# A change to a kernel

A Trainium2 kernel in raw Bass for eight cores. Each change is traced through the code before it is run; then its result is given, and at the end why.

## The inputs

From the reference program:

~~~python
kernel_name = 'mk_conv_seq_d1_conv_nhwc64_785c9d'
~~~

The reference program's inputs, by name, type and shape, before any split over the cores:

~~~text
x: float32 [2, 256, 64, 64]
L0_conv_spiral_eye: float32 [4096, 4096]
L0_conv_despiral_eye: float32 [4096, 4096]
L0_conv_despiral_r_eye: float32 [4096, 4096]
L0_conv_ln_gamma: float32 [256]
L0_conv_ln_beta: float32 [256]
L0_conv_m1_in_proj: float32 [256, 1024]
L0_conv_m1_conv_w: float32 [512, 4]
L0_conv_m1_conv_b: float32 [512]
L0_conv_m1_x_proj: float32 [512, 48]
L0_conv_m1_dt_w: float32 [16, 512]
L0_conv_m1_dt_b: float32 [512]
L0_conv_m1_A_log: float32 [512, 16]
L0_conv_m1_D: float32 [512]
L0_conv_m1_out_proj: float32 [512, 256]
L0_conv_m2_in_proj: float32 [256, 1024]
L0_conv_m2_conv_w: float32 [512, 4]
L0_conv_m2_conv_b: float32 [512]
L0_conv_m2_x_proj: float32 [512, 48]
L0_conv_m2_dt_w: float32 [16, 512]
L0_conv_m2_dt_b: float32 [512]
L0_conv_m2_A_log: float32 [512, 16]
L0_conv_m2_D: float32 [512]
L0_conv_m2_out_proj: float32 [512, 256]
L0_conv_conv_w: float32 [256, 512]
L0_conv_conv_b: float32 [256]
~~~

## The kernel

This version passes the check below. Parts that the changes do not touch are left out, as marked.

~~~python
from contextlib import ExitStack
import concourse.bass as bass
from concourse import mybir
F32 = mybir.dt.float32
BF16 = mybir.dt.bfloat16
I32 = mybir.dt.int32
ALU = mybir.AluOpType
ACT = mybir.ActivationFunctionType
CORES = 8
P = 128
BATCH, DIM, L = 2, 256, 4096
DIRS = 2
SHARES = CORES // BATCH
LO = L // SHARES
DIN, DS, DTR, TAPS = 512, 16, 16, 4
T = 512
NCH = L // T
KD = DIM // P
KI = DIN // P
NT = L // P
NTO = LO // P
NEYE = NT + DIRS * NTO
UNITS = DIRS * NCH
TC = T // P
PAD = TAPS - 1
EPS = 1e-5
SP_CLIP = 40.0
W = 2 * DS
LAG = 2
RING = 5
HALVES = 2
KH = KI // HALVES
PAIRS = DS // 2
STEPS_PER_UNIT = HALVES * PAIRS
BLOCKS = 4
B_RING, C_RING = 2, 3
X_RING = 4
PIECES = 4
PIECE = NT // PIECES
FIND_RING, COUNT_RING = PIECES, 2
EARLY_TILES = 8
EARLY_RING = 16
C_LAG = 2
GATE_AFTER = 7
SILU_AFTER = 5
FLAG_UNIT = UNITS - 1
STEPS = {0: [("x0", 1), ("x1", 1)], 1: [("x2", 1), ("x3", 1)], 2: [("c0", 1)], 3: [("c1", 1)],
         4: [("c2", 1), ("t2", -1), ("t3", -1)], 5: [("c3", 1), ("z0", 0)], 6: [("z1", 0), ("z2", 0)], 7: [("proj", 1)],
         8: [("d0", 1), ("d1", 1)], 10: [("z3", 0)], 11: [("o0", -1)], 12: [("o1", -1)], 13: [("d2", 1), ("d3", 1)],
         15: [("t0", 0), ("t1", 0)]}
MAKE = (2, 0, 9, 0)
LATE_MAKE = (0, 0, 9, 0)
GRAB = (0, 1, 0, 9)
SOFT_AT = {(8, 0): (0, 0), (8, 1): (0, 1), (8, 2): (1, 0), (8, 3): (1, 1), (9, 0): (2, 0), (9, 1): (2, 1),
           (13, 0): (0, 2), (13, 1): (0, 3), (13, 2): (1, 2), (13, 3): (1, 3), (14, 0): (2, 2), (14, 1): (2, 3)}
STEP_SIZES = {9: (0, 1), 14: (2, 3)}
SUMS_AT = {(9, 2): (0, 0, 0), (9, 3): (0, 0, 1), (1, 2): (-1, 1, 0), (1, 3): (-1, 1, 1)}
POOL_TWO = (1, 5, 9, 13)
GATHER_UNITS = 6
def vector_blocks(g):
    n, s = divmod(g, STEPS_PER_UNIT)
    return BLOCKS - 2 if n >= GATHER_UNITS and s in POOL_TWO else BLOCKS - 1
def find_steps():
    at = {EARLY_TILES: 1, EARLY_TILES + 1: 3, EARLY_TILES + 2: 5, EARLY_TILES + 3: 7}
    for i in range(EARLY_TILES + 4, NT):
        n, slot = divmod(i - EARLY_TILES - 2, 4)
        at[i] = n * STEPS_PER_UNIT + (3, 7, 11, 15)[slot]
    for i in range(NT, NEYE):
        n, half = divmod(i - NT, 2)
        at[i] = (n + GATHER_UNITS) * STEPS_PER_UNIT + (7, 15)[half]
    return at
FIND_AT = find_steps()
GATHER_LATER, MOMENTS_LATER, NORM_LATER = 2, 3, 4
TURN_AT = {i: (i // TC - 2) * STEPS_PER_UNIT + (12, 12, 15, 15)[i % TC] for i in range(EARLY_TILES, NT)}
COUNT_STEPS = [n * STEPS_PER_UNIT + s for n in range(UNITS) for s in range(STEPS_PER_UNIT)
               if n >= GATHER_UNITS or s % 2 == 0][:NEYE * PIECES]
COUNT_AT = {g: p for p, g in enumerate(COUNT_STEPS)}
FIND_RELOAD, COUNT_RELOAD = 3, 4
def slot_of(p):
    return p % EARLY_RING if p < PIECES * EARLY_TILES else p % FIND_RING
def before(p):
    return max((o for o in range(p) if slot_of(o) == slot_of(p)), default=None)
def turns(p):
    return sum(slot_of(o) == slot_of(p) for o in range(p + 1))
def block_products(kind, n):
    return [(kind + str(j), n) for j in range(KI)]
TAIL = [("t2", UNITS - 1), ("t3", UNITS - 1), ("o0", UNITS - 1), ("o1", UNITS - 1)]
class Plan:
    def __init__(self, again):
        self.again = again
        first = (block_products("x", 0) + block_products("c", 0) + [("proj", 0)] + block_products("d", 0))
        if not again:
            first = ([("f", 0), ("f", 1), ("f", 2), ("n", 0), ("f", 3), ("n", 1), ("n", 2), ("n", 3)]
                     + block_products("x", 0) + [("f", 4), ("c0", 0), ("c1", 0), ("f", 5), ("c2", 0), ("c3", 0), ("n", 4),
                                                 ("proj", 0), ("n", 5), ("f", 6)] + block_products("d", 0)
                     + [("f", 7), ("n", 6), ("n", 7)])
        self.first = first
        self.products = first + [p for n in range(UNITS) for s in range(STEPS_PER_UNIT) for p in self.step(n, s)] + TAIL
        self.index = {p: i for i, p in enumerate(self.products)}
    def step(self, n, s):
        g = n * STEPS_PER_UNIT + s
        mine = []
        if not self.again:
            mine += [("f", i) for i, at in FIND_AT.items() if at == g and s in (7, 15)]
        mine += [(kind, n + later) for kind, later in STEPS.get(s, []) if 0 <= n + later < UNITS]
        if not self.again:
            mine += [("f", i) for i, at in FIND_AT.items() if at == g and s not in (7, 15)]
            mine += [("n", i) for i, at in TURN_AT.items() if at == g]
            if n == 0 and s in (11, 12):
                mine += [("w" + str(k), s - 11) for k in range(KI)]
            if n == FLAG_UNIT and s == 6:
                mine.append(("flag", 0))
        return mine
class Carve:
    def __init__(self, arena):
        self.arena, self.at = arena, 0
    def take(self, n):
        a = self.arena[:, self.at:self.at + n]
        self.at += n
        assert self.at <= self.arena.shape[1], (self.at, self.arena.shape)
        return a
class Layout:
    def __init__(self, arena):
# ... lines 124 to 143 left out
        self.x_in_words = c.take(2 * KD * T)
        self.x_in = [self.x_in_words[:, b * KD * T:(b + 1) * KD * T].rearrange("p (k n) -> p k n", k=KD) for b in range(2)]
        self.x_pre = c.take(KI * (T + PAD)).rearrange("p (k n) -> p k n", k=KI)
        self.xs = [c.take(KI * T).rearrange("p (k n) -> p k n", k=KI) for _ in range(2)]
        self.zs = [c.take(KI * T).rearrange("p (k n) -> p k n", k=KI) for _ in range(2)]
        self.y_tok = c.take(TC * KH * P).rearrange("p (q n) -> p q n", q=TC)
        self.delta = [c.take(KI * T).rearrange("p (k n) -> p k n", k=KI) for _ in range(2)]
        self.u = c.take(KI * T).rearrange("p (k n) -> p k n", k=KI)
        self.b_bc = [c.take(2 * T) for _ in range(B_RING)]
        self.c_bc = [c.take(2 * T) for _ in range(C_RING)]
        self.proj = c.take(T)
        self.state = [c.take(DS * KI).rearrange("p (s k) -> p s k", s=DS) for _ in range(DIRS)]
        late = c.take(TC * DIM + KI * T)
        self.res = late[:, 0:TC * DIM].rearrange("p (q n) -> p q n", q=TC)
        self.yg = late[:, TC * DIM:].rearrange("p (k n) -> p k n", k=KI)
# ... lines 159 to 182 left out
    def __init__(self, lay, sem, name):
        self.lay = lay
        self.x_ld, self.z_ld, self.proj_ld = sem(name + "w_x_ld"), sem(name + "w_z_ld"), sem(name + "w_proj_ld")
    def load_x(self, queue, t, d):
        queue.dma_start(self.lay.w_in[:, :, 0:DIN], t["in_proj"][d][:, :, 0:DIN]).then_inc(self.x_ld, 16)
    def load_z(self, queue, t, d):
        queue.dma_start(self.lay.w_in[:, :, DIN:], t["in_proj"][d][:, :, DIN:]).then_inc(self.z_ld, 16)
    def load_projections(self, queue, t, d):
        lay = self.lay
        queue.dma_start(lay.w_proj[:, :, 0:W], t["x_proj"][d][:, :, DTR:]).then_inc(self.proj_ld, 16)
        queue.dma_start(lay.w_proj[:, :, W:], t["x_proj"][d][:, :, 0:DTR]).then_inc(self.proj_ld, 16)
        queue.dma_start(lay.w_dt[W:W + DTR], t["dt_w"][d]).then_inc(self.proj_ld, 16)
def build(nc, t):
    with ExitStack() as ctx:
        def sem(name):
            return ctx.enter_context(nc.semaphore(name))
        def psum(name, shape):
            return ctx.enter_context(nc.psum_tensor(name, shape, F32))
        y_ps = psum("y_ps", [P, 2, T])
        da_ps = psum("da_ps", [P, BLOCKS, T])
        g_ps = psum("g_ps", [P, 2, T])
        words = 54 * 1024 - 512 + 300
        arena = ctx.enter_context(nc.sbuf_tensor("arena", [P, words], F32))
        xt_scr = nc.dram_tensor("xt_scr", (NCH, P, KD * T), F32).ap()
        tok_scr = nc.dram_tensor("tok_scr", (DIRS * L, DIM), F32).ap()
        bc_scr = nc.dram_tensor("bc_scr", (UNITS, W, T), F32).ap()
        rows = ctx.enter_context(nc.sbuf_tensor("rows", [P, NEYE], I32))
        perm = ctx.enter_context(nc.sbuf_tensor("perm", [1, 2], I32))
        lay = Layout(arena)
# ... lines 212 to 216 left out
def dense_prologue(nc, t, arena, lay, y_ps, g_ps, xt_scr, perm, sem):
# ... lines 218 to 230 left out
    with nc.Block() as block:
# ... lines 232 to 249 left out
            def normed_transposes(i):
                pe.wait_ge(xn_done, i + 1)
                if i:
                    pe.wait_ge(tr_used, KD * i)
                for h in range(KD):
                    m = nc.tensor.transpose(g_ps[:, 0, h * P:(h + 1) * P], xn[:, i % 2, h * P:(h + 1) * P], ident)
                m.then_inc(tr_done, 1)
# ... lines 257 to 286 left out
        def _(act):
            def take_transposes(i):
                ch, q = divmod(i, TC)
                act.wait_ge(tr_done, i + 1)
                if q == 0 and ch:
                    act.wait_ge(xt_out, 16 * ch)
                for h in range(KD):
                    nc.scalar.activation(xtf[:, h, q * P:(q + 1) * P], g_ps[:, 0, h * P:(h + 1) * P], ACT.Identity,
                                         bias=gb[:, KD + h:KD + h + 1], scale=gb[:, h:h + 1]).then_inc(tr_used, 1)
            gathered = act.value_load(perm[0:1, 0:1], min_val=0, max_val=1)
            with act.If(gathered == 0):
                nc.scalar.preload_act_table_set("natural_log_exp_and_others")
                for i in range(NT):
# ... lines 300 to 302 left out
                    nc.scalar.activation(rstd[:, i % 2:i % 2 + 1], lnv[:, i % 2:i % 2 + 1], ACT.Exp,
                                         scale=-0.5).then_inc(rstd_done, 1)
                    if i:
                        take_transposes(i - 1)
                take_transposes(NT - 1)
def scan_phase(nc, t, lay, y_ps, da_ps, g_ps, xt_scr, tok_scr, bc_scr, rows, perm, got_ld, all_sems, again):
    name = "again_" if again else ""
    def sem(of):
        return all_sems(name + of)
    def once(of):
        return None if again else all_sems(of)
    plan = Plan(again)
    index = plan.index
    ident, hb, x_in, x_pre, xs, zs = lay.ident, lay.hb, lay.x_in, lay.x_pre, lay.xs, lay.zs
    delta, u, y_tok, yg, res, proj, state = lay.delta, lay.u, lay.y_tok, lay.yg, lay.res, lay.proj, lay.state
    b_bc, c_bc, a_neg = lay.b_bc, lay.c_bc, lay.a_neg
    conv_w = [a[:, 0:KI * TAPS].rearrange("p (k a) -> p k a", k=KI) for a in lay.small]
    conv_b = [a[:, KI * TAPS:KI * (TAPS + 1)] for a in lay.small]
    dt_b = [a[:, KI * (TAPS + 1):KI * (TAPS + 2)] for a in lay.small]
    d_skip = [a[:, KI * (TAPS + 2):KI * (TAPS + 3)] for a in lay.small]
    a_log = [a[:, KI * (TAPS + 3):] for a in lay.small]
# ... lines 324 to 337 left out
    made, taken, skipped = sem("made"), sem("taken"), sem("skipped")
    silu_x_done, silu_z_done = sem("silu_x_done"), sem("silu_z_done")
    bc_out, b_ld, c_ld = sem("bc_out"), [sem(f"b_ld{i}") for i in range(B_RING)], [sem(f"c_ld{i}") for i in range(C_RING)]
    soft, delta_ready, u_ready = sem("soft"), sem("delta_ready"), sem("u_ready")
    bu_ready, da_ready, scanned = sem("bu_ready"), sem("da_ready"), sem("scanned")
    saved, hc_vector, hc_pool, summed, gated = sem("saved"), sem("hc_vector"), sem("hc_pool"), sem("summed"), sem("gated")
    res_out, y_out, carried = sem("res_out"), sem("y_out"), sem("carried")
    W_PROJ_LOADS = 16 * 3
    SOFTS = 3 * KI
    LAST0 = NCH - 1
    def took(kind, n):
        return index[kind, n] + 1
    def vector_times_c(g, b):
        return sum(vector_blocks(o) for o in range(g)) + min(b + 1, vector_blocks(g))
    def saves(g):
        return sum(2 if vector_blocks(o) == BLOCKS - 2 else 3 for o in range(g + 1))
    def state_of(g, b):
        n, s = divmod(g, STEPS_PER_UNIT)
        half, pair = divmod(s, PAIRS)
        return state[n // NCH], 2 * pair + b // 2, KH * half + b % 2
    def from_scratch(n):
        return again or n >= NCH
    def eye_source(p):
        i, h = divmod(p, PIECES)
        if i < NT:
            return t["spiral"][i][:, PIECE * h:PIECE * (h + 1), :]
        d, r = divmod(i - NT, NTO)
        half, h = divmod(h, PIECES // 2)
        return t["despiral"][r, 2 * d + half][:, PIECE * h:PIECE * (h + 1), :]
    def load_eye(queue, p):
        o = before(p)
        if o is not None:
            queue.wait_ge(made, index["f", o // PIECES] + 1)
        queue.dma_start(lay.eye[slot_of(p)].rearrange("p (b n) -> p b n", b=PIECE),
                        eye_source(p)).then_inc(eye_ld[slot_of(p)], 16)
    def load_count(queue, p):
        if p >= COUNT_RING:
            queue.wait_ge(counted, p - COUNT_RING + 1)
        else:
            for o in range(EARLY_TILES):
                if slot_of(PIECES * o) == FIND_RING:
                    queue.wait_ge(made, index["f", o] + 1)
        queue.dma_start(lay.counts[p % COUNT_RING].rearrange("p (b n) -> p b n", b=PIECE),
                        eye_source(p)).then_inc(count_ld[p % COUNT_RING], 16)
    def sync_program(sp):
        if not again:
            sp.dma_start(lay.consts, t["consts"][:, 0:9]).then_inc(const_ld, 16)
            sp.dma_start(lay.places, t["consts"][:, 9:]).then_inc(const_ld, 16)
            for p in range(2 * PIECES):
                load_eye(sp, p)
            sp.dma_start(lay.ident, t["ident"]).then_inc(ident_ld, 16)
            sp.dma_start(lay.gb, t["ln"]).then_inc(gb_ld, 16)
            for d in range(DIRS):
                sp.dma_start(lay.small[d], t["small"][d]).then_inc(small_ld, 16)
            for p in range(2 * PIECES, 3 * PIECES):
                load_eye(sp, p)
            weights.load_x(sp, t, 0)
            for p in range(3 * PIECES, 5 * PIECES):
                load_eye(sp, p)
            weights.load_projections(sp, t, 0)
            for p in range(5 * PIECES, (EARLY_TILES + 1) * PIECES):
                load_eye(sp, p)
            weights.load_z(sp, t, 0)
            for d in range(DIRS):
                sp.dma_start(lay.op_t[d], t["out_proj"][d]).then_inc(fold_ld, 16)
                sp.dma_start(lay.cw_t[d], t["conv_w"][d]).then_inc(fold_ld, 16)
            for p in range(COUNT_RING):
                load_count(sp, p)
        else:
            weights.load_x(sp, t, 0)
            weights.load_z(sp, t, 0)
            weights.load_projections(sp, t, 0)
            for b in range(2):
                sp.dma_start(x_in[b], xt_scr[b].rearrange("p (k n) -> p k n", k=KD)).then_inc(x_ld[b], 16)
        for g in range(UNITS * STEPS_PER_UNIT):
            n, s = divmod(g, STEPS_PER_UNIT)
            first = 2 * (s % PAIRS)
            if s == 0:
                sp.wait_ge(bc_out, 16 * (n + 1))
            if g >= B_RING:
                sp.wait_ge(bu_ready, g - B_RING + 1)
            sp.dma_start(b_bc[g % B_RING], bc_scr[n, first:first + 2].rearrange("(o s) t -> o (s t)", o=1).to_broadcast([P, 2 * T])
                         ).then_inc(b_ld[g % B_RING], 16)
            if g >= C_RING:
                sp.wait_ge(hc_pool, g - C_RING + 1)
                sp.wait_ge(hc_vector, vector_times_c(g - C_RING, BLOCKS))
            sp.dma_start(c_bc[g % C_RING], bc_scr[n, DS + first:DS + first + 2].rearrange("(o s) t -> o (s t)", o=1)
                         .to_broadcast([P, 2 * T])).then_inc(c_ld[g % C_RING], 16)
            if not again:
                for i in range(EARLY_TILES, NEYE - 1):
                    if FIND_AT[i] + FIND_RELOAD == g:
                        for h in range(PIECES):
                            load_eye(sp, PIECES * (i + 1) + h)
                p = COUNT_AT.get(g - COUNT_RELOAD)
                if p is not None and p + COUNT_RING < NEYE * PIECES:
                    load_count(sp, p + COUNT_RING)
    def tensor_program(pe):
        def make(kind, n):
            at = index[kind, n]
            bank = g_ps[:, at % 2]
            if at >= 2:
                pe.wait_ge(taken, at - 1)
                was, m = plan.products[at - 2]
                if was[0] == "d":
                    pe.wait_ge(delta_ready, KI * m + int(was[1]) + 1)
            if kind == "f":
                for b in range(NT):
# ... lines 445 to 447 left out
                    if b % PIECE == 0:
                        pe.wait_ge(eye_ld[slot_of(p)], 16 * turns(p))
                    c = b % PIECE
                    high = lay.eye[slot_of(p)][:, c * P:(c + 1) * P].bitcast(BF16)[:, 1::2]
# ... lines 452 to 523 left out
        def sums_at(q, k):
            return y_ps[:, q // 2, (q % 2 * KH + k) * P:(q % 2 * KH + k + 1) * P]
        def sum_block(g, b):
            if b < vector_blocks(g):
                pe.wait_ge(hc_vector, vector_times_c(g, b))
            elif b == vector_blocks(g):
                pe.wait_ge(hc_pool, g + 1)
            last = g % PAIRS == PAIRS - 1 and b // KH == 1
            for q in range(TC):
                m = nc.tensor.matmul(sums_at(q, b % KH), hb[g % RING][:, b, q * P:(q + 1) * P], ident,
                                     is_transpose=True, start=False, stop=last, skip_group_check=True)
            if b == BLOCKS - 1:
                m.then_inc(summed, 1)
        def skips(n, half):
            if n == 0 and half == 0:
                pe.wait_ge(cleared, 1)
            pe.wait_ge(silu_x_done, n + 1)
            for q in range(TC):
                if n or half:
                    pe.wait_ge(y_out, 2 * (HALVES * n + half - 1) + q // 2 + 1)
                for k in range(KH):
                    at = KH * half + k
                    m = nc.tensor.matmul(sums_at(q, k), xs[n % 2][:, at, q * P:(q + 1) * P], lay.skip_diag[n // NCH][:, at],
                                         start=(k == 0 and q % 2 == 0), stop=False, skip_group_check=True)
            m.then_inc(skipped, 1)
        for p in plan.first:
            make(*p)
        for n in range(UNITS):
            for s in range(STEPS_PER_UNIT):
                todo = plan.step(n, s)
                g = n * STEPS_PER_UNIT + s
                for b in range(BLOCKS):
                    for _ in range((LATE_MAKE if s in (10, 15) else MAKE)[b]):
                        if todo:
                            make(*todo.pop(0))
                    if s % PAIRS == LAG and b == 0:
                        skips(n, s // PAIRS)
                    if g >= LAG:
                        sum_block(g - LAG, b)
# ... lines 563 to 568 left out
    def scalar_program(act):
        def take(kind, n):
# ... lines 571 to 574 left out
            if kind == "c0" and n >= 2:
                act.wait_ge(u_ready, HALVES * (n - 1))
                act.wait_ge(skipped, HALVES * (n - 1))
            if kind[0] == "z" and n >= 2:
                act.wait_ge(gated, KI * (n - 2) + int(kind[1]) + 1)
# ... lines 580 to 620 left out
            elif kind[0] == "z":
                a = nc.scalar.activation(zs[n % 2][:, int(kind[1])], bank, ACT.Copy)
            elif kind == "proj":
                a = nc.scalar.activation(proj[0:W + DTR], bank[0:W + DTR], ACT.Copy)
            elif kind[0] == "d":
                j = int(kind[1])
                if n >= 2:
                    act.wait_ge(u_ready, HALVES * (n - 1))
                a = nc.scalar.activation(delta[n % 2][:, j], bank, ACT.Relu, scale=-1.0,
                                         bias=lay.clip_dt[n // NCH][:, j:j + 1])
            elif kind[0] == "t":
                a = nc.scalar.activation(yg[:, int(kind[1])], bank, ACT.Copy)
            else:
                i = int(kind[1])
                a = nc.scalar.activation(res[:, 2 * i:2 * i + 2].rearrange("p q n -> p (q n)"), bank, ACT.Copy)
            a.then_inc(taken, 1)
        def after(kind, n):
            if kind == "proj":
                act.wait_ge(taken, took("proj", n))
                act.dma_start(bc_scr[n], proj[0:W]).then_inc(bc_out, 16)
            elif kind == "o1":
                act.wait_ge(taken, took("o1", n))
                act.dma_start(tok_scr[n * T:(n + 1) * T].rearrange("(q p) n -> p q n", p=P), res).then_inc(res_out, 16)
            elif kind == "n" and n % TC == TC - 1:
                act.wait_ge(taken, took("n", n))
                m = n // TC
                act.dma_start(xt_scr[m], x_in[m % 2].rearrange("p k n -> p (k n)")).then_inc(xt_out, 16)
            elif kind == "x3" and n == LAST0:
                weights.load_x(act, t, 1)
            elif kind == "d3" and n == LAST0:
                weights.load_projections(act, t, 1)
            elif kind == "z3":
                if n + 2 < UNITS and from_scratch(n + 2):
                    m = n + 2
                    if not again:
                        act.wait_ge(xt_out, 16 * NCH)
                    act.dma_start(x_in[m % 2], xt_scr[m if m < NCH else UNITS - 1 - m].rearrange("p (k n) -> p k n", k=KD)
                                  ).then_inc(x_ld[m % 2], 16)
                if n == LAST0:
                    weights.load_z(act, t, 1)
        def count(p):
            act.wait_ge(count_ld[p % COUNT_RING], 16 * (p // COUNT_RING + 1))
            nc.scalar.activation(lay.counts[p % COUNT_RING], lay.counts[p % COUNT_RING], ACT.Exp, scale=-3e38,
                                 accum_out=lay.zeros[:, p:p + 1]).then_inc(counted, 1)
        def normalise(i):
            at = slice(i % X_RING, i % X_RING + 1)
            act.wait_ge(mv_done, i + 1)
            if i >= X_RING:
                act.wait_ge(xn_done, i - X_RING + 1)
            nc.scalar.activation(lay.lnv[:, at], lay.mv[:, i % X_RING, 1:2], ACT.Ln, bias=lay.eps).then_inc(ln_done, 1)
            nc.scalar.activation(lay.neg_mean[:, at], lay.mv[:, i % X_RING, 0:1], ACT.Copy, scale=-1.0).then_inc(neg_done, 1)
            act.wait_ge(ln_done, i + 1)
            nc.scalar.activation(lay.rstd[:, at], lay.lnv[:, at], ACT.Exp, scale=-0.5).then_inc(rstd_done, 1)
            act.wait_ge(neg_done, i + 1)
            act.wait_ge(rstd_done, i + 1)
            nc.scalar.activation(lay.shift[:, at], lay.neg_mean[:, at], ACT.Copy, scale=lay.rstd[:, at]).then_inc(shift_done, 1)
            act.wait_ge(shift_done, i + 1)
            nc.scalar.activation(lay.x_tok[:, i % X_RING], lay.x_tok[:, i % X_RING], ACT.Identity, scale=lay.rstd[:, at],
                                 bias=lay.shift[:, at]).then_inc(xn_done, 1)
        def save_banks(g, b, blocks):
            where, st, k = state_of(g, b)
            act.wait_ge(hc_vector, vector_times_c(g, b + blocks - 1))
            nc.scalar.activation(where[:, st, k:k + blocks], da_ps[:, b:b + blocks, T - 1], ACT.Copy).then_inc(saved, 1)
        def save_buffers(g, b):
            where, st, k = state_of(g, b)
            blocks = BLOCKS - b
            act.wait_ge(scanned, BLOCKS * (g + 1))
            nc.scalar.activation(where[:, st, k:k + blocks], hb[g % RING][:, b:, T - 1], ACT.Copy).then_inc(saved, 1)
        def save_low(g):
            save_banks(g, 0, 2)
        def save_high(g):
            save_buffers(g, vector_blocks(g))
            if vector_blocks(g) == BLOCKS - 1:
                save_banks(g, 2, 1)
        def take_sums(n, half, i):
            act.wait_ge(summed, n * STEPS_PER_UNIT + PAIRS * (half + 1))
            if half and i == 0:
                act.wait_ge(made, took("t1", n))
            elif n and i == 0:
                act.wait_ge(made, took("t3", n - 1))
            nc.scalar.activation(y_tok[:, 2 * i:2 * i + 2].rearrange("p q n -> p (q n)"), y_ps[:, i],
                                 ACT.Copy).then_inc(y_out, 1)
        def silu_x(n):
            act.wait_ge(taken, took("c3", n))
            nc.scalar.activation(xs[n % 2], xs[n % 2], ACT.Silu).then_inc(silu_x_done, 1)
        def silu_z(n):
            act.wait_ge(taken, took("z3", n))
            nc.scalar.activation(zs[n % 2], zs[n % 2], ACT.Silu).then_inc(silu_z_done, 1)
        def softplus(f, j, n):
            block = delta[n % 2][:, j]
            if f == 1:
                act.wait_ge(taken, took("d" + str(j), n))
                nc.scalar.activation(block, block, ACT.Exp, scale=-1.0, bias=lay.clip).then_inc(soft, 1)
            else:
                act.wait_ge(soft, 2 * (KI * n + j // 2 * 2) + j % 2 + 1)
                nc.scalar.activation(block, block, ACT.Ln, bias=1.0).then_inc(soft, 1)
        def taps_on_diagonals(d):
            for k in range(KI):
                for a in range(TAPS):
                    m = nc.scalar.activation(lay.conv_diag[:, k, a], ident, ACT.Copy, scale=conv_w[d][:, k, a:a + 1])
            m.then_inc(diag_ready, 1)
        def softplus_pair(n, j):
            for of in (j, j + 1):
                take("d" + str(of), n)
                after("d" + str(of), n)
            for f in (1, 2):
                for of in (j, j + 1):
                    softplus(f, of, n)
# ... lines 729 to 779 left out
            silu_x(0)
            nc.scalar.preload_act_table_set("natural_log_exp_and_others")
            take("proj", 0)
            after("proj", 0)
            softplus_pair(0, 0)
            softplus_pair(0, 2)
        for n in range(UNITS):
            front = n + 1 < UNITS
            for s in range(STEPS_PER_UNIT):
                todo = plan.step(n, s)
                g = n * STEPS_PER_UNIT + s
                if s % PAIRS == 0:
                    act.wait_ge(delta_ready, KI * n + KH * (s // PAIRS + 1))
                for b in range(BLOCKS):
                    if g and b == 0:
                        save_low(g - 1)
                    if g and b == 2:
                        save_high(g - 1)
                    if g and b % 2 == 0:
                        act.wait_ge(saved, saves(g - 2) + (1 if b == 0 else saves(g - 1) - saves(g - 2)))
                    if g and b < vector_blocks(g - 1):
                        act.wait_ge(hc_vector, vector_times_c(g - 1, b))
                    elif g:
                        act.wait_ge(scanned, BLOCKS * (g - 1) + b + 1)
                    _, st, k = state_of(g, b)
                    nc.scalar.activation(da_ps[:, b], delta[n % 2][:, k], ACT.Exp,
                                         scale=a_neg[n // NCH][:, k, st:st + 1]).then_inc(da_ready, 1)
                    if (s, b) in SUMS_AT:
                        back, half, i = SUMS_AT[s, b]
                        if n + back >= 0:
                            take_sums(n + back, half, i)
                    if front and (s, b) in SOFT_AT:
                        f, j = SOFT_AT[s, b]
                        if f == 0:
                            p = todo.pop(0)
                            assert p == ("d" + str(j), n + 1)
                            take(*p)
                            after(*p)
                        else:
                            softplus(f, j, n + 1)
                    for _ in range(GRAB[b]):
                        if not todo:
                            break
                        p = todo.pop(0)
                        take(*p)
                        after(*p)
                    if b == 1 and not again:
                        for i in range(EARLY_TILES, NT):
                            if FIND_AT[i] + NORM_LATER == g:
                                normalise(i)
                    if b == 2 and not again and g in COUNT_AT:
                        count(COUNT_AT[g])
                assert not todo
                if front and s == SILU_AFTER:
                    silu_x(n + 1)
                    if n:
                        silu_z(n - 1)
                    nc.scalar.preload_act_table_set("natural_log_exp_and_others")
                if n == LAST0 - 1 and s == SILU_AFTER + 1:
                    act.wait_ge(made, took("c3", LAST0))
                    taps_on_diagonals(1)
                if not front and s in (SILU_AFTER, SILU_AFTER + 5):
                    silu_z(UNITS - 2 if s == SILU_AFTER else UNITS - 1)
                    nc.scalar.preload_act_table_set("natural_log_exp_and_others")
                if not again and n == FLAG_UNIT and s == 4:
                    act.wait_ge(hit_ready, 1)
                    act.wait_ge(counted, NEYE * PIECES)
                    for d, tiles in enumerate((slice(0, NT), slice(NT, NEYE))):
                        size = (tiles.stop - tiles.start)
                        cells = slice(tiles.start * PIECES, tiles.stop * PIECES)
                        nc.scalar.activation(lay.hit[:, tiles], lay.hit[:, tiles], ACT.Identity, bias=lay.minus_one,
                                             accum_out=lay.misses[:, 2 * d:2 * d + 1]).then_inc(missed, 1)
                        nc.scalar.activation(lay.zeros[:, cells], lay.zeros[:, cells],
                                             ACT.Identity, bias=lay.minus_zeros,
                                             accum_out=lay.misses[:, 2 * d + 1:2 * d + 2]).then_inc(missed, 1)
        save_low(UNITS * STEPS_PER_UNIT - 1)
        save_high(UNITS * STEPS_PER_UNIT - 1)
        for i in range(2):
            take_sums(UNITS - 1, 1, i)
        for p in TAIL:
            take(*p)
            after(*p)
        act.wait_ge(res_out, 16 * UNITS)
    def gpsimd_program(pool):
        def times_c(g):
            first = vector_blocks(g)
            h = hb[g % RING][:, first:]
            pool.wait_ge(saved, saves(g))
            pool.wait_ge(c_ld[g % C_RING], 16 * (g // C_RING + 1))
            nc.gpsimd.tensor_tensor(h, h, c_bc[g % C_RING][:, T:].unsqueeze(1).to_broadcast([P, BLOCKS - first, T]),
                                    ALU.mult).then_inc(hc_pool, 1)
        def times_step(n, half):
            blocks = slice(KH * half, KH * (half + 1))
            pool.wait_ge(silu_x_done, n + 1)
            pool.wait_ge(delta_ready, KI * n + KH * (half + 1))
            if n:
                pool.wait_ge(bu_ready, (n - 1) * STEPS_PER_UNIT + PAIRS * (half + 1))
            nc.gpsimd.tensor_tensor(u[:, blocks], delta[n % 2][:, blocks], xs[n % 2][:, blocks], ALU.mult).then_inc(u_ready, 1)
        def gate(n, k):
            pool.wait_ge(taken, took(f"t{k}", n))
            pool.wait_ge(silu_z_done, n + 1)
            nc.gpsimd.tensor_tensor(yg[:, k], yg[:, k], zs[n % 2][:, k], ALU.mult).then_inc(gated, 1)
        def gather_x(i):
            pool.wait_ge(rows_ready, 2 * (i + 1))
            if i >= X_RING:
                pool.wait_ge(made, took("n", i - X_RING))
            pool.indirect_dma_start(lay.x_tok[:, i % X_RING], None, t["x_tok"],
                                    bass.IndirectOffsetOnAxis(ap=rows[:, i:i + 1], axis=0)).then_inc(x_got[i % X_RING], 16)
        def gather_value(i):
            pool.wait_ge(rows_ready, 2 * (i + 1))
            pool.indirect_dma_start(lay.vals[:, i:i + 1], None, t["eyes"].rearrange("i p (l o) -> (i p l) o", o=1),
                                    bass.IndirectOffsetOnAxis(ap=lay.offs[:, i:i + 1], axis=0),
                                    element_offset=i * P * L).then_inc(value_got, 16)
        if not again:
# ... lines 894 to 896 left out
            gather_x(EARLY_TILES - 1)
            pool.wait_ge(made, took("f", EARLY_TILES - 1))
        else:
            times_step(0, 0)
        for n in range(UNITS):
            for s in range(STEPS_PER_UNIT):
# ... lines 903 to 920 left out
                if not again:
# ... lines 922 to 928 left out
                    if n == FLAG_UNIT and s == 2:
                        pool.wait_ge(value_got, 16 * NEYE)
                        nc.gpsimd.tensor_scalar(lay.hit, lay.vals, 1.0, None, ALU.is_equal).then_inc(hit_ready, 1)
                    if n == FLAG_UNIT and s == 10:
                        pool.wait_ge(taken, took("flag", 0))
                        pool.wait_ge(fault_done, 1)
                        nc.gpsimd.tensor_scalar(perm[:, 0:2], lay.fault[0:1], 0.0, None, ALU.is_equal).then_inc(perm_set, 1)
        for g in range(UNITS * STEPS_PER_UNIT - C_LAG, UNITS * STEPS_PER_UNIT):
            times_c(g)
# ... lines 938 to 941 left out
                                        bass.IndirectOffsetOnAxis(ap=rows[:, NT + i:NT + i + 1], axis=0)
                                        ).then_inc(got_ld[i], 16)
    def vector_program(dve):
        def step_sizes(n, j, at):
            bank = g_ps[:, at % 2]
            dve.wait_ge(soft, 2 * (KI * n + j // 2 * 2) + 2 + j % 2 + 1)
            nc.vector.scalar_tensor_tensor(delta[n % 2][:, j], bank, dt_b[n // NCH][:, j:j + 1], delta[n % 2][:, j],
                                           ALU.add, ALU.max).then_inc(delta_ready, 1)
        def moments(i):
            dve.wait_ge(x_got[i % X_RING], 16 * (i // X_RING + 1))
            if i >= 2:
                dve.wait_ge(mv_done, i - 1)
            nc.vector.bn_stats(lay.stats[:, i % 2], lay.x_tok[:, i % X_RING]).then_inc(stat_done, 1)
            dve.wait_ge(stat_done, i + 1)
            if i >= X_RING:
                dve.wait_ge(xn_done, i - X_RING + 1)
            nc.vector.bn_aggr(lay.mv[:, i % X_RING], lay.stats[:, i % 2]).then_inc(mv_done, 1)
        def scan(g, b):
            where, st, k = state_of(g, b)
            if b == 0:
                dve.wait_ge(bu_ready, g + 1)
                if g >= STEPS_PER_UNIT:
                    dve.wait_ge(saved, saves(g - STEPS_PER_UNIT))
            dve.wait_ge(da_ready, BLOCKS * g + b + 1)
            h = da_ps[:, b] if b < vector_blocks(g) else hb[g % RING][:, b]
            nc.vector.tensor_tensor_scan(h, da_ps[:, b], hb[g % RING][:, b], where[:, st, k:k + 1],
                                         ALU.mult, ALU.add).then_inc(scanned, 1)
        def times_c(g, b):
            dve.wait_ge(c_ld[g % C_RING], 16 * (g // C_RING + 1))
            dve.wait_ge(scanned, BLOCKS * g + b + 1)
            nc.vector.tensor_tensor(hb[g % RING][:, b], da_ps[:, b], c_bc[g % C_RING][:, b // 2 * T:(b // 2 + 1) * T],
                                    ALU.mult).then_inc(hc_vector, 1)
# ... lines 974 to 1026 left out
        def _(sp):
            if not again:
                sync_program(sp)
            else:
                gathered = sp.value_load(perm[0:1, 0:1], min_val=0, max_val=1)
                with sp.If(gathered == 0):
                    sync_program(sp)
        @block.tensor
        def _(pe):
            if not again:
                tensor_program(pe)
            else:
                gathered = pe.value_load(perm[0:1, 0:1], min_val=0, max_val=1)
                with pe.If(gathered == 0):
                    tensor_program(pe)
        @block.scalar
        def _(act):
            if not again:
                scalar_program(act)
            else:
                gathered = act.value_load(perm[0:1, 0:1], min_val=0, max_val=1)
                with act.If(gathered == 0):
                    scalar_program(act)
        @block.gpsimd
        def _(pool):
            if not again:
                gpsimd_program(pool)
            else:
                gathered = pool.value_load(perm[0:1, 0:1], min_val=0, max_val=1)
                with pool.If(gathered == 0):
                    gpsimd_program(pool)
        @block.vector
        def _(dve):
            if not again:
                vector_program(dve)
            else:
                gathered = dve.value_load(perm[0:1, 0:1], min_val=0, max_val=1)
                with dve.If(gathered == 0):
                    vector_program(dve)
def epilogue(nc, t, arena, lay, y_ps, tok_scr, rows, perm, got_ld, sem):
# ... lines 1067 to 1071 left out
    NB = 4
# ... lines 1073 to 1094 left out
        def _(pool):
            gathered = pool.value_load(perm[0:1, 1:2], min_val=0, max_val=1)
            with pool.If(gathered == 1):
                for i in range(NTO):
                    at = NT + NTO + i
                    pool.indirect_dma_start(got[1][:, i], None, tok_scr,
                                            bass.IndirectOffsetOnAxis(ap=rows[:, at:at + 1], axis=0)
                                            ).then_inc(got_ld[i], 16)
        @block.scalar
        def _(act):
            for i in range(NTO):
                act.wait_ge(out_ready, i + 1)
                act.dma_start(t["out"][i * P:(i + 1) * P, :], out_sb[:, i]).then_inc(out_st, 16)
            act.wait_ge(out_st, 16 * NTO)
# ... lines 1109 to 1137 left out
def kernel(**inputs):
# ... lines 1139 to 1141 left out
    def blocks(a):
        return a.reshape(-1, P, a.shape[-1]).transpose(1, 0, 2)
    def both(f):
        return np.ascontiguousarray(np.stack([f("m1"), f("m2")]))
# ... lines 1146 to 1151 left out
    consts = np.concatenate([np.tile(np.array(fixed, np.float32), (P, 1)), L * lane[:, None], places.reshape(P, -1)], 1)
# ... lines 1153 to 1185 left out
    for k, a in cores[0].items():
        aps[k] = nc.dram_tensor(k + "_dram", a.shape, mybir.dt.from_np(a.dtype), kind="ExternalInput").ap()
    aps["out"] = nc.dram_tensor("out_dram", (LO, DIM), F32, kind="ExternalOutput").ap()
# ... lines 1189 to 1194 left out
~~~

## The check

Each version is built for the chip and then run in the instruction-level simulator with its race detector on. The run must end, and the outputs must be finite and agree with the reference within bounds. A version can fail by a data race, a semaphore race, a deadlock, NaN or inf, wrong values, a read of memory that it has not written, or a refusal by the build. The simulator fills memory that was never written with NaN and refuses most reads of bytes that still belong to an earlier tile.

## Change 1, to the kernel above

~~~diff
--- before.py
+++ after.py
@@ -37,9 +37,9 @@
 X_RING = 4
 PIECES = 4
 PIECE = NT // PIECES
-FIND_RING, COUNT_RING = PIECES, 2
+FIND_RING, COUNT_RING = PIECES, 3
 EARLY_TILES = 8
-EARLY_RING = 16
+EARLY_RING = FIND_RING + COUNT_RING + 10
 C_LAG = 2
 GATE_AFTER = 7
 SILU_AFTER = 5
@@ -50,7 +50,9 @@
          15: [("t0", 0), ("t1", 0)]}
 MAKE = (2, 0, 9, 0)
 LATE_MAKE = (0, 0, 9, 0)
-GRAB = (0, 1, 0, 9)
+LATE_STEPS = (10, 15)
+GRAB = (0, 0, 1, 9)
+GRAB_LATE = (1, 9, 0, 0)
 SOFT_AT = {(8, 0): (0, 0), (8, 1): (0, 1), (8, 2): (1, 0), (8, 3): (1, 1), (9, 0): (2, 0), (9, 1): (2, 1),
            (13, 0): (0, 2), (13, 1): (0, 3), (13, 2): (1, 2), (13, 3): (1, 3), (14, 0): (2, 2), (14, 1): (2, 3)}
 STEP_SIZES = {9: (0, 1), 14: (2, 3)}
@@ -71,11 +73,11 @@
     return at
 FIND_AT = find_steps()
 GATHER_LATER, MOMENTS_LATER, NORM_LATER = 2, 3, 4
-TURN_AT = {i: (i // TC - 2) * STEPS_PER_UNIT + (12, 12, 15, 15)[i % TC] for i in range(EARLY_TILES, NT)}
+TURN_AT = {i: (i // TC - 2) * STEPS_PER_UNIT + 12 for i in range(EARLY_TILES, NT)}
 COUNT_STEPS = [n * STEPS_PER_UNIT + s for n in range(UNITS) for s in range(STEPS_PER_UNIT)
                if n >= GATHER_UNITS or s % 2 == 0][:NEYE * PIECES]
 COUNT_AT = {g: p for p, g in enumerate(COUNT_STEPS)}
-FIND_RELOAD, COUNT_RELOAD = 3, 4
+FIND_RELOAD, COUNT_RELOAD = 3, 3
 def slot_of(p):
     return p % EARLY_RING if p < PIECES * EARLY_TILES else p % FIND_RING
 def before(p):
@@ -147,7 +149,8 @@
         self.xs = [c.take(KI * T).rearrange("p (k n) -> p k n", k=KI) for _ in range(2)]
         self.zs = [c.take(KI * T).rearrange("p (k n) -> p k n", k=KI) for _ in range(2)]
         self.y_tok = c.take(TC * KH * P).rearrange("p (q n) -> p q n", q=TC)
-        self.delta = [c.take(KI * T).rearrange("p (k n) -> p k n", k=KI) for _ in range(2)]
+        self.delta_low = c.take(KH * T).rearrange("p (k n) -> p k n", k=KH)
+        self.delta_high = [c.take(KH * T).rearrange("p (k n) -> p k n", k=KH) for _ in range(2)]
         self.u = c.take(KI * T).rearrange("p (k n) -> p k n", k=KI)
         self.b_bc = [c.take(2 * T) for _ in range(B_RING)]
         self.c_bc = [c.take(2 * T) for _ in range(C_RING)]
@@ -314,7 +317,7 @@
     plan = Plan(again)
     index = plan.index
     ident, hb, x_in, x_pre, xs, zs = lay.ident, lay.hb, lay.x_in, lay.x_pre, lay.xs, lay.zs
-    delta, u, y_tok, yg, res, proj, state = lay.delta, lay.u, lay.y_tok, lay.yg, lay.res, lay.proj, lay.state
+    u, y_tok, yg, res, proj, state = lay.u, lay.y_tok, lay.yg, lay.res, lay.proj, lay.state
     b_bc, c_bc, a_neg = lay.b_bc, lay.c_bc, lay.a_neg
     conv_w = [a[:, 0:KI * TAPS].rearrange("p (k a) -> p k a", k=KI) for a in lay.small]
     conv_b = [a[:, KI * TAPS:KI * (TAPS + 1)] for a in lay.small]
@@ -351,6 +354,10 @@
         return sum(vector_blocks(o) for o in range(g)) + min(b + 1, vector_blocks(g))
     def saves(g):
         return sum(2 if vector_blocks(o) == BLOCKS - 2 else 3 for o in range(g + 1))
+    def delta_half(n, half):
+        return lay.delta_high[n % 2] if half else lay.delta_low
+    def delta(n, j):
+        return delta_half(n, j // KH)[:, j % KH]
     def state_of(g, b):
         n, s = divmod(g, STEPS_PER_UNIT)
         half, pair = divmod(s, PAIRS)
@@ -374,9 +381,8 @@
         if p >= COUNT_RING:
             queue.wait_ge(counted, p - COUNT_RING + 1)
         else:
-            for o in range(EARLY_TILES):
-                if slot_of(PIECES * o) == FIND_RING:
-                    queue.wait_ge(made, index["f", o] + 1)
+            o = max(q for q in range(PIECES * EARLY_TILES) if slot_of(q) == FIND_RING + p)
+            queue.wait_ge(made, index["f", o // PIECES] + 1)
         queue.dma_start(lay.counts[p % COUNT_RING].rearrange("p (b n) -> p b n", b=PIECE),
                         eye_source(p)).then_inc(count_ld[p % COUNT_RING], 16)
     def sync_program(sp):
@@ -409,7 +415,7 @@
             weights.load_projections(sp, t, 0)
             for b in range(2):
                 sp.dma_start(x_in[b], xt_scr[b].rearrange("p (k n) -> p k n", k=KD)).then_inc(x_ld[b], 16)
-        for g in range(UNITS * STEPS_PER_UNIT):
+        def load_b(g):
             n, s = divmod(g, STEPS_PER_UNIT)
             first = 2 * (s % PAIRS)
             if s == 0:
@@ -418,11 +424,16 @@
                 sp.wait_ge(bu_ready, g - B_RING + 1)
             sp.dma_start(b_bc[g % B_RING], bc_scr[n, first:first + 2].rearrange("(o s) t -> o (s t)", o=1).to_broadcast([P, 2 * T])
                          ).then_inc(b_ld[g % B_RING], 16)
+        def load_c(g):
+            n, s = divmod(g, STEPS_PER_UNIT)
+            first = DS + 2 * (s % PAIRS)
             if g >= C_RING:
                 sp.wait_ge(hc_pool, g - C_RING + 1)
                 sp.wait_ge(hc_vector, vector_times_c(g - C_RING, BLOCKS))
-            sp.dma_start(c_bc[g % C_RING], bc_scr[n, DS + first:DS + first + 2].rearrange("(o s) t -> o (s t)", o=1)
+            sp.dma_start(c_bc[g % C_RING], bc_scr[n, first:first + 2].rearrange("(o s) t -> o (s t)", o=1)
                          .to_broadcast([P, 2 * T])).then_inc(c_ld[g % C_RING], 16)
+        for g in range(UNITS * STEPS_PER_UNIT):
+            load_b(g)
             if not again:
                 for i in range(EARLY_TILES, NEYE - 1):
                     if FIND_AT[i] + FIND_RELOAD == g:
@@ -431,6 +442,9 @@
                 p = COUNT_AT.get(g - COUNT_RELOAD)
                 if p is not None and p + COUNT_RING < NEYE * PIECES:
                     load_count(sp, p + COUNT_RING)
+            if g:
+                load_c(g - 1)
+        load_c(UNITS * STEPS_PER_UNIT - 1)
     def tensor_program(pe):
         def make(kind, n):
             at = index[kind, n]
@@ -553,7 +567,7 @@
                 todo = plan.step(n, s)
                 g = n * STEPS_PER_UNIT + s
                 for b in range(BLOCKS):
-                    for _ in range((LATE_MAKE if s in (10, 15) else MAKE)[b]):
+                    for _ in range((LATE_MAKE if s in LATE_STEPS else MAKE)[b]):
                         if todo:
                             make(*todo.pop(0))
                     if s % PAIRS == LAG and b == 0:
@@ -624,9 +638,12 @@
                 a = nc.scalar.activation(proj[0:W + DTR], bank[0:W + DTR], ACT.Copy)
             elif kind[0] == "d":
                 j = int(kind[1])
-                if n >= 2:
+                if n and j < KH:
+                    act.wait_ge(u_ready, HALVES * (n - 1) + 1)
+                    act.wait_ge(da_ready, BLOCKS * (STEPS_PER_UNIT * (n - 1) + PAIRS))
+                elif n >= 2:
                     act.wait_ge(u_ready, HALVES * (n - 1))
-                a = nc.scalar.activation(delta[n % 2][:, j], bank, ACT.Relu, scale=-1.0,
+                a = nc.scalar.activation(delta(n, j), bank, ACT.Relu, scale=-1.0,
                                          bias=lay.clip_dt[n // NCH][:, j:j + 1])
             elif kind[0] == "t":
                 a = nc.scalar.activation(yg[:, int(kind[1])], bank, ACT.Copy)
@@ -707,7 +724,7 @@
             act.wait_ge(taken, took("z3", n))
             nc.scalar.activation(zs[n % 2], zs[n % 2], ACT.Silu).then_inc(silu_z_done, 1)
         def softplus(f, j, n):
-            block = delta[n % 2][:, j]
+            block = delta(n, j)
             if f == 1:
                 act.wait_ge(taken, took("d" + str(j), n))
                 nc.scalar.activation(block, block, ACT.Exp, scale=-1.0, bias=lay.clip).then_inc(soft, 1)
@@ -783,10 +800,14 @@
             after("proj", 0)
             softplus_pair(0, 0)
             softplus_pair(0, 2)
+        late = []
         for n in range(UNITS):
             front = n + 1 < UNITS
             for s in range(STEPS_PER_UNIT):
                 todo = plan.step(n, s)
+                if s in LATE_STEPS:
+                    late, todo = todo, late
+                    assert not todo
                 g = n * STEPS_PER_UNIT + s
                 if s % PAIRS == 0:
                     act.wait_ge(delta_ready, KI * n + KH * (s // PAIRS + 1))
@@ -802,7 +823,7 @@
                     elif g:
                         act.wait_ge(scanned, BLOCKS * (g - 1) + b + 1)
                     _, st, k = state_of(g, b)
-                    nc.scalar.activation(da_ps[:, b], delta[n % 2][:, k], ACT.Exp,
+                    nc.scalar.activation(da_ps[:, b], delta(n, k), ACT.Exp,
                                          scale=a_neg[n // NCH][:, k, st:st + 1]).then_inc(da_ready, 1)
                     if (s, b) in SUMS_AT:
                         back, half, i = SUMS_AT[s, b]
@@ -817,17 +838,23 @@
                             after(*p)
                         else:
                             softplus(f, j, n + 1)
+                    for _ in range(GRAB_LATE[b]):
+                        if not late or s in LATE_STEPS:
+                            break
+                        p = late.pop(0)
+                        take(*p)
+                        after(*p)
                     for _ in range(GRAB[b]):
                         if not todo:
                             break
                         p = todo.pop(0)
                         take(*p)
                         after(*p)
-                    if b == 1 and not again:
+                    if b == 3 and not again:
                         for i in range(EARLY_TILES, NT):
                             if FIND_AT[i] + NORM_LATER == g:
                                 normalise(i)
-                    if b == 2 and not again and g in COUNT_AT:
+                    if b == 1 and not again and g in COUNT_AT:
                         count(COUNT_AT[g])
                 assert not todo
                 if front and s == SILU_AFTER:
@@ -852,6 +879,9 @@
                         nc.scalar.activation(lay.zeros[:, cells], lay.zeros[:, cells],
                                              ACT.Identity, bias=lay.minus_zeros,
                                              accum_out=lay.misses[:, 2 * d + 1:2 * d + 2]).then_inc(missed, 1)
+        for p in late:
+            take(*p)
+            after(*p)
         save_low(UNITS * STEPS_PER_UNIT - 1)
         save_high(UNITS * STEPS_PER_UNIT - 1)
         for i in range(2):
@@ -874,7 +904,7 @@
             pool.wait_ge(delta_ready, KI * n + KH * (half + 1))
             if n:
                 pool.wait_ge(bu_ready, (n - 1) * STEPS_PER_UNIT + PAIRS * (half + 1))
-            nc.gpsimd.tensor_tensor(u[:, blocks], delta[n % 2][:, blocks], xs[n % 2][:, blocks], ALU.mult).then_inc(u_ready, 1)
+            nc.gpsimd.tensor_tensor(u[:, blocks], delta_half(n, half), xs[n % 2][:, blocks], ALU.mult).then_inc(u_ready, 1)
         def gate(n, k):
             pool.wait_ge(taken, took(f"t{k}", n))
             pool.wait_ge(silu_z_done, n + 1)
@@ -945,7 +975,7 @@
         def step_sizes(n, j, at):
             bank = g_ps[:, at % 2]
             dve.wait_ge(soft, 2 * (KI * n + j // 2 * 2) + 2 + j % 2 + 1)
-            nc.vector.scalar_tensor_tensor(delta[n % 2][:, j], bank, dt_b[n // NCH][:, j:j + 1], delta[n % 2][:, j],
+            nc.vector.scalar_tensor_tensor(delta(n, j), bank, dt_b[n // NCH][:, j:j + 1], delta(n, j),
                                            ALU.add, ALU.max).then_inc(delta_ready, 1)
         def moments(i):
             dve.wait_ge(x_got[i % X_RING], 16 * (i // X_RING + 1))
~~~

### Trace

1. The hunks in order.
 - `COUNT_RING` goes 2 to 3 and `EARLY_RING` 16 to 17. This touches `lay.counts`, `lay.eye`, `count_ld` and `eye_ld`.
 - `LATE_STEPS = (10, 15)`, a new `GRAB` and `GRAB_LATE` change where the scalar queue takes products.
 - `TURN_AT` puts all four turns at step 12. `COUNT_RELOAD` goes 4 to 3.
 - `delta` (2 x 2048 words) becomes one `delta_low` (1024) and two `delta_high` (1024 each).
 - `delta(n, j)` and `delta_half` replace every printed use of the old list.
 - `load_count` gets a new first-trip wait.
 - The sync loop splits into `load_b(g)` and then `load_c(g - 1)`.
 - The d takes wait on `u_ready` and `da_ready`.
 - The scalar loop carries a `late` list, drained in the next step and after the last unit.
 - `normalise` moves to block 3 and `count` to block 1.

2. Ring slots. For p < 32 the slot is p % 17, and later p % 4. Does a count load overwrite an eye piece still in use? `load_count(0)` needs slot 4, whose early users are p = 4 and 21, so it waits for f5. Counts 1 and 2 take slots 5 and 6, last used by 22 and 23, also f5. Later pieces use slots 0 to 3 only. `before(32)` is 17 (f4) and `before(35)` is 20 (f5). f5 needs pieces 20 to 23, queued before 35, and no z weight. This closes by the `made` wait in `load_count`. How `Layout` places the slots is left out.

3. Space. `delta` shrinks from 4096 to 3072 words, and a third count piece is 8 x 128 = 1024 words. The printed growth is therefore zero net, and the full total cannot be formed from the printed lines.

4. `delta_low`, single-buffered. The question is whether `take("d0", n)` at (8,0) of unit n-1 overwrites values still being read. The scalar readers are the Exp blocks of steps 0 to 7, and the wait `da_ready >= BLOCKS * (16(n-1) + 8)` covers exactly those. For n = 1 that is 32, which step 7 reaches. The pool reader `times_step(n-1, 0)` is its increment number 2(n-1)+1, which is waited for. For n = 15 the values are 928 and 29. Steps 8 to 15 read columns 2 and 3, which are `delta_high[(n-1) % 2]`. This hazard closes.

5. `delta_high`. Unit 2 writes `delta_high[0]` after `u_ready >= 2`. Its Exp readers in unit 0 ended long before on the same queue, and later `da_ready` waits cover them. The SBUF and PSUM operands of `step_sizes` stay legal for the vector engine.

6. Sync order. Can `load_c(g-1)` wait behind something that needs it? `load_b(g)` waits for bu of step g-2. With a ring of five, that buffer needs the sums of step g-7, whose c load was issued earlier. At a unit boundary `load_b(16)` waits for `bc_out` 32, which follows proj of unit 1, taken at step 7 of unit 0. `load_c(15)` comes after that in time. No cycle appears in the printed lines; the bu issue lines are left out.

7. Turns. Tiles 12 to 15 are found at steps 11, 15, 19 and 23. `normalise(15)` runs at (27,3) and its turn is at step 28. The PE waits for `xn_done`, and nothing the scalar queue needs up to (27,3) follows that turn. `gather_x(16)` at step 29 waits for n12, made in step 28. These counts agree.

8. Step 15 deferral, with todo f, t0, t1. The PE makes f and t0 at b = 2, and t1 waits until f is taken, now at (0,0) of the next unit. Reaching that point needs products of step 15, whose bu needs the sums of step 10; the PE has already summed step 12. t0 and t1 are then taken at (0,1), and x0 and x1 at (0,2) and (0,3), so product order is kept. When the vector program first waits for f is left out, so that part stays open.

9. Step 10 deferral. `STEPS[10]` is `[("z3", 0)]`. In every unit, `if s in LATE_STEPS: late, todo = todo, late` leaves todo empty and late = [z3]. The late loop has `if not late or s in LATE_STEPS: break`, so nothing is taken during step 10. The take falls at (11,0). For units 0 to 14 the users include `silu_z(n - 1)` at step 5 of the next unit and the x_in load in `after`, which travels with the take. Those are fine.

10. The last unit, n = 15, has `front` false. At the end of s = 10 (`SILU_AFTER + 5`) the scalar queue runs `silu_z(UNITS - 1)`. Its first line is `act.wait_ge(taken, took("z3", n))`, that is, index of (z3, 15) plus 1. Can `taken` have that value? `take` increments it on the scalar engine, once per product and in plan order. The products before z3 have all been taken by the end of step 9 (d0 and d1 at (8,0) and (8,1) exist only for front units; proj likewise). So `taken` stands at index of (z3, 15), one short.

11. Could another increment supply the missing one? The take of z3 sits in `late` and is issued at s = 11, b = 0, later on the same queue. The wait blocks the sequence that holds the increment, and the Trainium skill's page on hangs names exactly this, an unsatisfiable semaphore wait. Before the change `GRAB[3] = 9` took z3 inside step 10, ahead of `silu_z`. The printed code has no other `taken` increment. The stop is certain on every schedule.

12. The tail drain `for p in late` holds t0 and t1 of unit 15 and keeps the order of `TAIL`, but it is never reached. The second `scan_phase` is not reached either.

13. Weighing. Buffers, rings and sync order close on the printed waits, and only the vector wait for f in step 8 is hidden. The scalar queue's wait on its own deferred take of z3 at unit 15, step 10, is met regardless of timing. The forecast is that the run stops there and is reported as a deadlock.

Verdict before the run: it deadlocks (chance of passing: 4 in 100).

### Result

The version deadlocked.

~~~text
DeadlockException: Deadlock detected!
simulate(): machine quiescent with 45 timeline(s) still parked — deadlock:
  core 0 I-11220: parked on SemWait { wait: SyncWait { sync_type: semaphore, id: 165, ant_name: Some("taken"), wait_mode: sem_ge_imm, wait_value: Some(449), wait_reg: None }, receive_overhead_ns: 29 }
  core 0 I-18313: parked on SemWait { wait: SyncWait { sync_type: semaphore, id: 165, ant_name: Some("taken"), wait_mode: sem_ge_imm, wait_value: Some(449), wait_reg: None }, receive_overhead_ns: 8 }
[cut]
~~~

## Trying a fix

Steps 10 and 11 of the trace found this. The message's 449 on `taken` is `took("z3", 15)`, since (z3, 15) has index 448. The second wait for 449 fits the PE's `make("o1", 14)`, index 450. The repair puts `silu_z(15)` after the deferred take at (11, 0).

~~~diff
--- before.py
+++ after.py
@@ -866,5 +866,5 @@
                     act.wait_ge(made, took("c3", LAST0))
                     taps_on_diagonals(1)
-                if not front and s in (SILU_AFTER, SILU_AFTER + 5):
+                if not front and s in (SILU_AFTER, SILU_AFTER + 6):
                     silu_z(UNITS - 2 if s == SILU_AFTER else UNITS - 1)
                     nc.scalar.preload_act_table_set("natural_log_exp_and_others")
~~~

In unit 15 `GRAB_LATE[0] = 1` takes z3 at (11, 0), so `taken` can reach 449 before `silu_z(15)` at the end of step 11. The gates of unit 15 wait for its t products, whose takes come after the loop, so the later Silu holds none of them back. No count or buffer changes. The run has met no race and no earlier stop in the rings and deferrals up to here; what remains is a second fault in the tail, part of which is left out, or wrong values, since the outputs were not compared. Chance of passing: 88 in 100.

The patched version passed the check.

The run confirms that waiting after the deferred take lets the scalar queue finish; the patched version was not run on a chip. The patch cures the fault and keeps every deferral of the change. It gives up the earlier place of the last Silu, which now also stands behind the work of step 11. No hunk of the change was tested alone.

## Why change 1 failed

Within one in-order instruction stream, a wait for a count must stand after the instruction that supplies it, unless another source can. This follows from the scalar queue's program order. Before the change, z3 was taken in step 10 and `silu_z(UNITS - 1)` ran at that step's end, so order alone protected the wait. A chip would hang too (not run): the wait precedes every remaining increment of `taken` on one in-order sequencer.

The trace in hindsight. The forecast was right and reached the real cause. Steps 9 to 11 decided it.

Step 11 is false in one detail: "Before the change `GRAB[3] = 9` took z3 inside step 10". The old tuple was `(0, 1, 0, 9)` and z3 was the only item of that step, so `GRAB[1] = 1` took it at block 1. Step 13 is false where it says that "only the vector wait for f in step 8 is hidden": the placing of the slots in step 2, the full total of words in step 3 and the bu lines of step 6 are left out too. Neither detail touches the cause.

Step 8 left the vector program's wait for f open, and step 6 rested partly on bu lines that are left out. The patched version keeps both arrangements and ends in the simulator, so neither deadlocks there.

To carry over. When a change defers takes to a later step of an in-order instruction stream, check each wait in that stream for the deferred item's count, especially in last-iteration branches with their own step numbers.
